# A change to a kernel

A Trainium2 kernel in raw Bass. Each change is traced through the code before it is run; then its result is given, and at the end why.

## The inputs

From the reference program:

~~~python
kernel_name = 'mk_adaln_d1_jaxref_r4_20a058'
_drawn_inputs = setup_inputs
def setup_inputs(seed: int=0):
    np.random.seed(seed)
    _w = jnp.asarray
    def _L0_attn_setup():
        import jax, jax.numpy as jnp
        import numpy as np
        EPS = 1e-06
        key = jax.random.key(seed)
        ks = jax.random.split(key, 8)
        B, S, D = (4, 512, 256)
        sc = 1.0 / np.sqrt(D)
        return {'x_seq': jax.random.normal(ks[0], (B, S, D), jnp.float32), 'Wq': jax.random.normal(ks[1], (D, D), jnp.float32) * sc, 'bq': jax.random.normal(ks[2], (D,), jnp.float32) * 0.01, 'Wk': jax.random.normal(ks[3], (D, D), jnp.float32) * sc, 'bk': jax.random.normal(ks[4], (D,), jnp.float32) * 0.01, 'Wv': jax.random.normal(ks[5], (D, D), jnp.float32) * sc, 'bv': jax.random.normal(ks[6], (D,), jnp.float32) * 0.01, 'gamma': jnp.float32(0.9)}
    _L0_attn_in = _L0_attn_setup()
    def _L0_ffn_setup():
        import jax, jax.numpy as jnp
        import numpy as np
        D_MODEL, D_FF, N_EXP = (256, 1024, 8)
        key = jax.random.key(seed)
        ks = jax.random.split(key, 8)
        s = lambda fan_in: 1.0 / np.sqrt(fan_in)
        x = jax.random.normal(ks[0], (4, 512, D_MODEL), dtype=jnp.float32)
        Wr = jax.random.uniform(ks[1], (N_EXP, D_MODEL), jnp.float32, -s(D_MODEL), s(D_MODEL))
        br = jax.random.uniform(ks[2], (N_EXP,), jnp.float32, -s(D_MODEL), s(D_MODEL))
        W1 = jax.random.uniform(ks[3], (N_EXP, D_FF, D_MODEL), jnp.float32, -s(D_MODEL), s(D_MODEL))
        b1 = jax.random.uniform(ks[4], (N_EXP, D_FF), jnp.float32, -s(D_MODEL), s(D_MODEL))
        W2 = jax.random.uniform(ks[5], (N_EXP, D_MODEL, D_FF), jnp.float32, -s(D_FF), s(D_FF))
        b2 = jax.random.uniform(ks[6], (N_EXP, D_MODEL), jnp.float32, -s(D_FF), s(D_FF))
        return {'x': x, 'Wr': Wr, 'br': br, 'W1': W1, 'b1': b1, 'W2': W2, 'b2': b2}
    _L0_ffn_in = _L0_ffn_setup()
    _L0_c = _w((lambda *s: np.random.randn(*s).astype(np.float32) * 0.05)(2, 256))
    _L0_wmod = _w((lambda *s: np.random.randn(*s).astype(np.float32) * 0.05)(256, 6 * 256) * 256 ** (-0.5))
    _d = {'L0_attn_x_seq': _L0_attn_in['x_seq'], 'L0_attn_Wq': _L0_attn_in['Wq'], 'L0_attn_bq': _L0_attn_in['bq'], 'L0_attn_Wk': _L0_attn_in['Wk'], 'L0_attn_bk': _L0_attn_in['bk'], 'L0_attn_Wv': _L0_attn_in['Wv'], 'L0_attn_bv': _L0_attn_in['bv'], 'L0_attn_gamma': _L0_attn_in['gamma'], 'L0_ffn_Wr': _L0_ffn_in['Wr'], 'L0_ffn_br': _L0_ffn_in['br'], 'L0_ffn_W1': _L0_ffn_in['W1'], 'L0_ffn_b1': _L0_ffn_in['b1'], 'L0_ffn_W2': _L0_ffn_in['W2'], 'L0_ffn_b2': _L0_ffn_in['b2'], 'L0_c': _L0_c, 'L0_wmod': _L0_wmod}
    _x0 = _d['L0_attn_x_seq']
    _d['L0_attn_x_seq'] = jax.random.normal(jax.random.fold_in(jax.random.key(seed), 1), (2, 2048, 256), dtype=_x0.dtype)
    del _x0
    return _d
def setup_inputs(seed=0):
    import zlib
    import numpy as np
    out = dict(_drawn_inputs(seed))
    spreads = {}
    factors = {'L0_attn_Wq': 5.674,
     'L0_attn_bq': 8.0,
     'L0_attn_Wk': 4.985,
     'L0_attn_bk': 8.0,
     'L0_attn_bv': 8.0,
     'L0_ffn_br': 3.467,
     'L0_ffn_b1': 8.0,
     'L0_ffn_b2': 8.0}
    for name, (base, spread) in spreads.items():
        noise = np.random.default_rng([zlib.crc32(name.encode()), seed]).standard_normal(out[name].shape)
        drawn = base * np.exp(spread * noise) if base else spread * noise
        out[name] = jnp.asarray(drawn.astype(out[name].dtype))
    for name, factor in factors.items():
        out[name] = (out[name] * factor).astype(out[name].dtype)
    return out
~~~

## The kernel

This version passes the check below. Parts that the changes do not touch are left out, as marked.

~~~python
from contextlib import ExitStack
import numpy as np
import concourse.bass as bass
from concourse import mybir
F32 = mybir.dt.float32
F16 = mybir.dt.float16
I32 = mybir.dt.int32
ALU = mybir.AluOpType
ACT = mybir.ActivationFunctionType
AX_X, AX_XY = mybir.AxisListType.X, mybir.AxisListType.XY
P = 128
B, S, D = 2, 2048, 256
DK = D // P
NE, F = 8, 1024
FK = F // P
NTOK = B * S
NCH = NTOK // P
NT = NCH + NE - 1
# ... lines 19 to 28 left out
for _name, _n in (("ident", P), ("before", P), ("ones", P), ("slot_no", P), ("tile_no", NT), ("weight8", NE),
# ... lines 30 to 43 left out
def constants():
# ... lines 45 to 53 left out
    put("tile_no", np.arange(NT)[None, :])
# ... lines 55 to 59 left out
def need(eng, sem, count):
    if isinstance(count, int) and count <= 0:
        return
    eng.wait_ge(sem, count)
# ... lines 64 to 83 left out
AHEAD = 2
# ... lines 85 to 91 left out
def build(nc, x, wqkv, wv_rows, bqkv, gamma, wr, brb, w_raw, b1, b2b, c_t, wmod, consts, out):
    rows = nc.dram_tensor("token_rows", [NTOK, 2 * D], F32, kind="Internal").ap()
    with ExitStack() as ctx:
        def sb(name, shape, dt=F32):
            return ctx.enter_context(nc.sbuf_tensor(name, shape, dt))
        def sem(name):
            return ctx.enter_context(nc.semaphore(name))
        bank = {n: ctx.enter_context(nc.psum_tensor(f"ps_{n}", [P, 512], F32))
                for n in ("o0", "o1", "qk", "va", "x", "k")}
# ... lines 101 to 116 left out
        b1_sb = sb("b1_sb", [P, NE, FK])
        b2_sb = sb("b2_sb", [P, NE, D])
# ... lines 119 to 126 left out
        slot_token = sb("slot_token", [P, NT], I32)
        slot_late = sb("slot_late", [P, NT])
        slot_early = sb("slot_early", [P, NT])
        tile_matrix = sb("tile_matrix", [P, NT], I32)
# ... lines 131 to 163 left out
        tok = cut(8, 2 * D)
        hid = cut(FK, P)
        done_rows = cut(4, D)
        gate_now = cut(4, D)
        gate_part = cut(2, D)
        tok_s = cut(4, DK * P)
        hid_s = cut(2, FK * P)
        consts_now = cut(8, FK + 2)
        assert at[0] <= 11360
        tile_consts = sb("tile_consts", [P, NE, FK + 2])
        tok_parts = tok_s.bitcast(F16).rearrange("p r (i k t) -> p r i k t", i=2, k=DK)
        hid_parts = hid_s.bitcast(F16).rearrange("p r (i f t) -> p r i f t", i=2, f=FK)
# ... lines 176 to 206 left out
        den_eps, head_bits = scales[:, 12:13], scales[:, 13:14]
        scale_qk = sb("scale_qk", [P, DK, B])
        squares = gate_b.bitcast(F16)
        c16 = sb("c16", [P, 3 * P + NT + NCH], F16)
        code16 = c16[:, 3 * P + NT:3 * P + NT + NCH]
        before_less_all16, ones16 = c16[:, 0:P], c16[:, P:2 * P]
        slot_no16, tile_no16 = c16[:, 2 * P:3 * P], c16[:, 3 * P:3 * P + NT]
        def con(name):
            a, b = COLS[name]
            return cst[:, a:b]
        ident = con("ident")
        s_const, s_x = sem("constants_landed"), [sem(f"x_landed_{b}") for b in range(4)]
        s_cmod = [sem(f"wmod_part_landed_{i}") for i in range(3)]
        s_gamma, s_wqkv, s_misc, s_b2 = (sem("gamma_landed"), sem("wqkv_landed"), sem("biases_landed"),
                                         sem("b2_landed"))
        s_floor = sem("w_floors_ready")
        s_filler = sem("filler_cleared")
        s_hot, s_minus, s_numbers, s_distance, s_act_bits, s_tokens = map(sem, (
            "tiles_hot", "minus_slot_ready", "token_numbers_ready", "slot_distance_ready",
            "last_slots_hot", "slot_tokens_ready"))
        s_wr = sem("wr_landed")
        s_qkm, s_qks, s_ss, s_wvm, s_wvs, s_sv, s_whq, s_whv, s_hhs, s_decayed = map(sem, (
            "qk_bound_lane", "qk_bound_all", "qk_scale_ready", "v_bound_lane", "v_bound_all", "v_scale_ready",
            "qk_weights_hi", "v_weights_hi", "h_hi_ready", "decay_scaled"))
        s_late, s_bias_v = sem("late_setup_done"), sem("bias_v_ready")
        s_gat, s_vb, s_rows, s_rows_sb, s_gbt, s_gbrow, s_gb_sb = map(sem, (
            "gate_a_ready", "v_bias_gated", "mod_rows_done", "mod_rows_ready", "gate_b_ready", "gate_b_rows_done",
            "gate_b_rows_ready"))
        s_wraw, s_c = sem("w_raw_landed"), sem("c_landed")
        s_piece = sem("w_sums_cleared")
# ... lines 237 to 242 stand in the diff
            "b1_max_lane", "x_scale_step", "x_scale_ready",
            "consts16_ready", "hid_hi_ready", "hid_lo_ready", "tok_hi_ready", "tok_lo_ready"))
        s_tx = sem("tokens_transposed")
        s_cexp, s_csilu, s_modt, s_modt_ready = (sem("c_exp_ready"), sem("c_silu_ready"), sem("mod_t_done"),
                                                 sem("mod_t_ready"))
        s_garow, s_u, s_usum, s_gu, s_wvx, s_wvb, s_wqk = map(sem, (
            "gate_a_rows_done", "router_scaled", "router_sums_done", "router_gated",
            "router_through_v_done", "v_weights_ready", "qk_weights_ready"))
        s_bqkp, s_bqk, s_vbias, s_setup_read, s_wvr = map(sem, (
            "qk_bias_done", "qk_bias_ready", "v_bias_done", "setup_banks_read", "wv_rows_landed"))
        s_xe = sem("x_routed_ready")
        s_setup = sem("setup_step")
        s_pow = sem("power_step")
        s_marks = sem("marks")
        s_decay, s_init = sem("decay_ready"), sem("state_cleared")
        (s_st1, s_mv1, s_rs1s, s_rs1, s_xn1, s_xt, s_ht) = map(sem, (
            "stats1", "mean_var1", "rstd1_step", "rstd1", "xn1_ready", "x_transposed", "h_t_ready"))
        (s_qkp, s_vp, s_q, s_k, s_qg, s_v) = map(sem, (
            "qk_projected", "v_projected", "q_ready", "k_ready", "qg_ready", "v_ready"))
        (s_kx, s_kg, s_sc, s_att) = map(sem, ("k_transposed", "kg_ready", "scores_done", "att_ready"))
        (s_o, s_kv, s_state, s_den, s_rden, s_x1) = map(sem, (
            "attended_done", "kv_done", "state_ready", "den_ready", "rden_ready", "x1_ready"))
        (s_st2, s_mv2, s_rs2s, s_rs2, s_xn2, s_h2s, s_h2) = map(sem, (
            "stats2", "mean_var2", "rstd2_step", "rstd2", "xn2_ready", "h2_step", "h2_ready"))
        s_lgr = sem("logits_ready")
        s_sx = [sem(f"x1_stored_{b}") for b in range(B)]
        s_sh = [sem(f"h2_stored_{b}") for b in range(B)]
        s_route, s_chosen, s_rank, s_bits, s_ids, s_routed = map(sem, (
            "route_step", "chosen_ready", "ranks_done", "slots_hot", "ids_done", "routed"))
        s_in = [sem(f"tokens_gathered_{r}") for r in range(8)]
        s_out = [sem(f"rows_scattered_{r}") for r in range(4)]
        (s_idx, s_prep, s_hp, s_ha, s_hd, s_hx, s_hta, s_htd, s_y, s_ys, s_done) = map(sem, (
            "tokens_cleared", "tile_constants_step",
            "hidden_done", "hidden_ready_act", "hidden_ready_dve", "hidden_transposed", "hid_t_ready_act",
            "hid_t_ready_dve", "y_done", "y_step", "rows_done"))
        scratch = arena[:, 8 * 2 * D:11360]
        chosen16 = sb("chosen16", [P, NCH * NE], F16)[:]
        within = sb("within_expert", [P, NE * NCH], F16)
        pick = sb("pick", [P, NCH * (NE + 2)])
        top, best = pick[:, 0:NCH], pick[:, NCH:2 * NCH]
        hot = pick[:, 2 * NCH:NCH * (NE + 2)].rearrange("p (n e) -> p n e", e=NE)
        chosen_ne = chosen16.rearrange("p (e n) -> p n e", e=NE)
        minus_slot = scratch[:, 3392 + NCH * NT // 2:3392 + NCH * NT // 2 + NCH]
        distance = scratch[:, 6144:7168].bitcast(F16).rearrange("p (n s) -> p n s", s=P)
        in_tile = scratch[:, 2112:2112 + NCH * NT // 2].bitcast(F16).rearrange("p (n t) -> p n t", t=NT)
        in_slot = scratch[:, 4096:4096 + NCH * P // 2].bitcast(F16).rearrange("p (n s) -> p n s", s=P)
        block = ctx.enter_context(nc.Block())
        def att_item(k, u, lag):
            return item(k, u, lag, B, NCH)
        def ffn_item(k, u, lag):
            return item(k, u, lag, FFN[0], NT)
        def alone(eng, *waits):
            for w, c in waits:
                need(eng, w, c)
                eng.sem_inc(s_marks, 1)
        def matrix_at(k, lag):
            m = k - lag
            return m if not isinstance(m, int) or 0 <= m < NM else None
        def squared(m):
            return m + 1 + (HALVES - 1) * max(m + 1 - LANDS, 0)
        def landing(m):
            return (m + STAGES - 1 - (NM - 1) % STAGES) % STAGES + NM + 1 - STAGES
        def piece(v, i):
            return v[:, i * (MW // PIECES):(i + 1) * (MW // PIECES)]
        def raw_piece(m, i):
            return piece(raw_w[:, bass.ds(landing(m), 1), :].rearrange("p a c -> p (a c)"), i)
        def part_piece(m, part, i):
            return piece(w[:, bass.ds(m, 1), part, :].rearrange("p a c -> p (a c)"), i)
        def tile_t(n):
            return bank[("x", "kv0")[n % 2]][:, 0:DK * P]
        def load_matrix(eng, m):
            alone(eng, (s_wraw, 16 * m), (s_wlo, m - STAGES + 1))
            eng.dma_start(raw_w[:, bass.ds(landing(m), 1), :].rearrange("p a c -> p (a c)"),
                          w_raw[bass.ds(m, 1)].rearrange("a p c -> p (a c)")).then_inc(s_wraw, 16)
        def token_row(g, r):
            return r * S + g * P
        @block.sync
        def _(sp):
            sp.dma_start(c_sb, c_t).then_inc(s_c, 16)
            def slot(k, u):
                if it := att_item(k, u, LOAD):
                    n, g, r = it
                    alone(sp, (s_x[n % 4], n // 4 * 16), (s_x1, n - 7))
                    sp.dma_start(x_sb[:, r, g % 4, 0:D],
                                 x[bass.ds(token_row(g, r), P), :]).then_inc(s_x[n % 4], 16)
                    if n == 1:
                        sp.dma_start(cst[:], consts).then_inc(s_const, 16)
                        sp.dma_start(wqkv_sb, wqkv).then_inc(s_wqkv, 16)
                        sp.dma_start(bqkv_sb[:], bqkv).then_inc(s_wqkv, 16)
                        sp.dma_start(wr_sb[:], wr).then_inc(s_wr, 16)
                    if n == 3:
                        sp.dma_start(br_sb[:], brb).then_inc(s_misc, 16)
                        sp.dma_start(b1_sb[:], b1).then_inc(s_misc, 16)
                        sp.dma_start(wv_rows_sb, wv_rows).then_inc(s_wvr, 16)
                if (k, u) in FIRST_LOADS:
                    if k < 0:
                        sp.wait_ge(s_wqkv, 32)
                    load_matrix(sp, FIRST_LOADS.index((k, u)))
                if u == 0 and STAGES - 1 <= k < NM - 1:
                    load_matrix(sp, k + 1)
                if it := att_item(k, u, ATTEND):
                    n, g, r = it
                    alone(sp, (s_sx[r], g * 16), (s_x1, n + 1))
                    sp.dma_start(rows[bass.ds(token_row(g, r), P), 0:D], x1_sb[:, r, g % 2, 0:D]).then_inc(s_sx[r], 16)
                if isinstance(k, int) and (k, u) == (1, 0):
                    sp.dma_start(b2_sb[:], b2b).then_inc(s_b2, 16)
                if it := att_item(k, u, NORM2):
                    n, g, r = it
                    alone(sp, (s_sh[r], g * 16), (s_h2, n + 1))
                    sp.dma_start(rows[bass.ds(token_row(g, r), P), D:2 * D], h2[:, r, :]).then_inc(s_sh[r], 16)
            slots(sp, *ATT, slot)
        @block.gpsimd
        def _(pool):
# ... lines 356 to 358 left out
            def inverse_deviations(j, s_mv, mv, rs, s_step, s_ready):
                q = j % 2
                pool.wait_ge(s_mv, 2 * j + 2)
                pool.tensor_tensor(rs[:, q, :, 0], mv[:, q, :, 1], fixed[:, 1:2].to_broadcast([P, B]),
                                   ALU.add).then_inc(s_step, 1)
# ... lines 364 to 371 left out
            for i, value in enumerate((-0.5, LN_EPS)):
                pool.memset(fixed[:, i:i + 1], value).then_inc(s_init, 1)
            pool.wait_ge(s_init, INIT)
            def slot(k, u):
# ... lines 376 to 383 left out
                if it := att_item(k, u, NORM2):
# ... lines 385 to 393 left out
                    pool.tensor_tensor(h2[:, r, :], xn2[:, r, :], shift_b[:, r, :], ALU.add).then_inc(s_h2, 1)
# ... lines 395 to 412 left out
            pool.tensor_tensor(in_tile[:, by_act:NCH, :], in_tile[:, by_act:NCH, :],
                               code16[:, by_act:NCH].unsqueeze(2).to_broadcast([P, ACT_CHUNKS, NT]),
                               ALU.mult).then_inc(s_numbers, 1)
            pool.wait_ge(s_wscale, NM)
            of_scale = w_scale[:].rearrange("p (e a) -> p e a", a=2)
            of_unscale = w_unscale[:].rearrange("p (e a) -> p e a", a=2)
            pool.tensor_tensor(tile_consts[:, :, 0:FK], b1_sb[:], of_scale[:, :, 1:2].to_broadcast([P, NE, FK]),
                               ALU.mult).then_inc(s_prep, 1)
            pool.tensor_tensor(tile_consts[:, :, FK:FK + 1], of_unscale[:, :, 0:1], of_unscale[:, :, 1:2],
                               ALU.mult).then_inc(s_prep, 1)
            pool.memset(tile_consts[:, :, FK + 1:FK + 2], 0.0).then_inc(s_prep, 1)
            pool.wait_ge(s_prep, 3)
            pool.tensor_tensor(tile_consts[:, :, 0:FK], tile_consts[:, :, 0:FK],
                               hid_unit.unsqueeze(2).to_broadcast([P, NE, FK]), ALU.mult).then_inc(s_prep, 1)
            pool.tensor_tensor(tile_consts[:, :, FK:FK + 1], tile_consts[:, :, FK:FK + 1],
                               y_unit.unsqueeze(2).to_broadcast([P, NE, 1]), ALU.mult).then_inc(s_prep, 1)
            pool.wait_ge(s_prep, 5)
            pool.wait_ge(s_tokens, 1)
            def slot(k, u):
                done, ahead = ffn_item(k, u, 1), ffn_item(k, u, -6)
                if ahead:
                    n, g, r = ahead
                    need(pool, s_done, n - 7)
                    need(pool, s_in[r], 16 * g)
                    pool.indirect_dma_start(tok[:, r, :], None, rows,
                                            bass.IndirectOffsetOnAxis(slot_token[:, n:n + 1], 0),
                                            bounds_check=NTOK - 1, oob_is_err=False).then_inc(s_in[r], 16)
                    if n == 0:
                        pool.wait_ge(s_routed, 1)
                    m = pool.value_load(tile_matrix[0:1, n:n + 1], min_val=0, max_val=NM - 2)
                    consts_of = tile_consts[:].rearrange("p e (a f) -> p (e a) f", a=2)[:, bass.ds(m, 2), :]
# ... lines 444 to 453 stand in the diff
                                            done_rows[:, r % 4, :], None, bounds_check=NTOK - 1,
                                            oob_is_err=False).then_inc(s_out[n % 4], 16)
            slots(pool, *FFN, slot)
            for r in range(4):
                pool.wait_ge(s_out[r], 16 * ((NT + 3 - r) // 4))
        @block.scalar
        def _(act):
            act.dma_start(gamma_sb, gamma).then_inc(s_gamma, 16)
            for i, (a, b) in enumerate(((0, 2 * D), (2 * D, 5 * D), (5 * D, 6 * D))):
                act.dma_start(wmod_sb[:, :, a:b], wmod[:, :, a:b]).then_inc(s_cmod[i], 16)
            act.wait_ge(s_c, 16)
            act.activation(c_exp, c_sb, ACT.Exp, scale=-1.0).then_inc(s_cexp, 1)
            def square_matrix(k):
                if (m := matrix_at(k, MAX)) is None:
                    return
                act.wait_ge(s_wraw, 16 * (m + 1))
                if m == 0:
                    act.wait_ge(s_piece, 1)
                if m < LANDS:
                    act.activation(w[:, m, 0, :], raw_w[:, landing(m), :], ACT.Square,
                                   accum_out=w_piece[:, m, 0:1]).then_inc(s_wboth, 1)
                    return
                for i in range(HALVES):
                    need(act, s_wboth, squared(m - 1) + i)
                    half = raw_w[:, landing(m), i * (MW // HALVES):(i + 1) * (MW // HALVES)]
                    act.activation(squares, half.rearrange("p (b c) -> p b c", b=B), ACT.Square,
                                   accum_out=w_piece[:, m, i:i + 1]).then_inc(s_wboth, 1)
            def hi_piece(k, u, j, last=False):
                if (m := matrix_at(k, HI)) is not None:
                    if isinstance(m, int) and (m == NM - 1) != last:
# ... lines 484 to 489 left out
                    act.activation(part_piece(m, 0, i), raw_piece(m, i), ACT.Copy,
                                   scale=w_scale[:, bass.ds(m, 1)]).then_inc(s_whi, 1)
            def slot(k, u):
                if it := att_item(k, u, SCORE):
# ... lines 494 to 501 left out
                    if n == 0:
                        act.wait_ge(s_rows, 1)
                        for b, rows_b in enumerate((shift_b, scale_b)):
# ... lines 505 to 563 left out
            for j in range(ACT_CHUNKS // 8):
                of_batch = slice(8 * j, 8 * j + 8)
# ... lines 566 to 574 left out
            def hidden(n, r, h):
                act.wait_ge(s_hp, 2 * n + h + 1)
                act.wait_ge(s_ready, n + 1)
                need(act, s_hlo, 2 * n + h - 1)
                for f in range(4 * h, 4 * h + 4):
                    last = act.activation(hid[:, f, :], bank[("qk", "va")[h]][:, (f % 4) * P:(f % 4 + 1) * P],
                                          ACT.Relu, bias=consts_now[:, r, f:f + 1], scale=HID_SCALE)
                last.then_inc(s_ha, 1)
            def hidden_hi(n, r, h):
                act.wait_ge(s_ha, 2 * n + h + 1)
                need(act, s_y, n - 1)
                act.activation(hid_parts[:, r % 2, 0, 4 * h:4 * h + 4, :], hid[:, 4 * h:4 * h + 4, :],
                               ACT.Copy).then_inc(s_hhi, 1)
            def early_gate(n):
                need(act, s_gate, n - 1)
# ... lines 590 to 593 left out
            def slot(k, u):
                if (it := ffn_item(k, u, -1)) and it[0] > 0:
                    early_gate(it[0])
                if it := ffn_item(k, u, 0):
# ... lines 598 to 600 left out
                if it := ffn_item(k, u, 0):
                    hidden(it[0], it[2], 1)
                    hidden_hi(it[0], it[2], 1)
            def token_hi(k, u):
                if it := ffn_item(k, u, -AHEAD):
# ... lines 606 to 611 left out
        def _(dve):
# ... lines 613 to 619 left out
            step(dve.tensor_scalar(c_exp, c_exp, 1.0, None, ALU.add))
# ... lines 621 to 627 left out
            def powers():
                dve.wait_ge(s_const, 16)
                dve.wait_ge(s_gamma, 16)
                step(dve.tensor_tensor_scan(decay[:], gamma_sb.to_broadcast([P, P]), con("ident"), 0.0,
                                            ALU.mult, ALU.add))
# ... lines 633 to 648 left out
            def first_mods():
                dve.wait_ge(s_modt, 1)
                dve.tensor_copy(shift_at, mods_of(0, 1))
                dve.tensor_scalar(scale_at, mods_of(1, 2), 1.0, None, ALU.add).then_inc(s_modt_ready, 1)
            def gate(to, raw):
# ... lines 654 to 656 left out
                return dve.scalar_tensor_tensor(to, tiny_sign, -1.0, tiny_mag, ALU.add, ALU.mult)
            def each_expert(by_width):
                return by_width.unsqueeze(3).to_broadcast([P, DK, B, NE])
            def router_scale():
# ... lines 661 to 664 left out
                dve.tensor_scalar(scale_bt, mods_of(4, 5), 1.0, None, ALU.add)
# ... lines 666 to 678 left out
            def power_of_two(largest, scale, whole, back):
                step(dve.tensor_scalar(head_bits.bitcast(I32), largest.bitcast(I32), EXPONENT, None, ALU.bitwise_and))
                step(dve.tensor_scalar(scale.bitcast(I32), head_bits.bitcast(I32), -1.0, float((TOP + 254) * EXP_ONE),
                                       ALU.mult, ALU.add))
                dve.tensor_scalar(back.bitcast(I32), head_bits.bitcast(I32), float(-(TOP + 10) * EXP_ONE), None, ALU.add)
# ... lines 684 to 719 left out
            def router_centre():
                dve.wait_ge(s_usum, 1)
                sums = bank["va"][:, 32:32 + B * NE].rearrange("p (b e) -> p b e", b=B)
                step(dve.scalar_tensor_tensor(u_t[:], sums.unsqueeze(1).to_broadcast([P, DK, B, NE]), -1.0 / D, u_t[:],
                                              ALU.mult, ALU.add))
                dve.wait_ge(s_gat, 1)
                dve.tensor_tensor(gu_t[:], u_t[:], each_expert(gate_at), ALU.mult).then_inc(s_gu, 1)
            def projection_biases():
# ... lines 728 to 730 left out
                step(dve.tensor_tensor(bqk_t[:], sums[:, 0:2 * DK], of_width[:, 0:2 * DK].to_broadcast([P, 2 * DK, B]),
                                       ALU.add))
                dve.tensor_scalar(bqk_t[:], bqk_t[:], qk_all, None, ALU.mult).then_inc(s_bqk, 1)
                step(dve.tensor_tensor(vb_t[:], sums[:, 2 * DK:3 * DK],
                                       of_width[:, 2 * DK:3 * DK].to_broadcast([P, DK, B]), ALU.add))
# ... lines 736 to 753 left out
            def setup_read():
# ... lines 755 to 758 left out
                dve.tensor_tensor(logit_c[:], of_late[:, 0:B * NE].rearrange("p (b e) -> p b e", b=B),
                                  br_sb[:].unsqueeze(1).to_broadcast([P, B, NE]), ALU.add).then_inc(s_setup_read, 1)
# ... lines 761 to 765 left out
            def scale_of(largest, scale, unscale, s_step, base, s_to):
                dve.tensor_scalar(bits.bitcast(I32), largest.bitcast(I32), EXPONENT, None,
                                  ALU.bitwise_and).then_inc(s_step, 1)
                dve.wait_ge(s_step, base + 1)
                dve.tensor_scalar(scale.bitcast(I32), bits.bitcast(I32), -1.0, float((TOP + 254) * EXP_ONE),
                                  ALU.mult, ALU.add)
                dve.tensor_scalar(unscale.bitcast(I32), bits.bitcast(I32), float(-TOP * EXP_ONE), None,
                                  ALU.add).then_inc(s_to, 1)
            def token_scale():
                step(dve.scalar_tensor_tensor(x_most[:, 2:3], x_all[:, 0:1], float(D) ** 0.5, x_all[:, 1:2],
                                              ALU.mult, ALU.add))
# ... lines 777 to 785 left out
                step(dve.scalar_tensor_tensor(w_most, b1_max[:, 0:1], float(P), w_most, ALU.mult, ALU.add))
            def consts16():
                dve.tensor_copy(c16[:, 0:P], con("before"))
                dve.tensor_copy(c16[:, P:2 * P], con("ones"))
                dve.tensor_copy(code16, con("token_code"))
                step(dve.tensor_copy(c16[:, 2 * P:3 * P + NT], cst[:, COLS["slot_no"][0]:COLS["tile_no"][1]]))
            def lo_piece(k, u, j, last=False):
# ... lines 793 to 796 left out
                last = dve.scalar_tensor_tensor(part_piece(m, 1, i), raw_piece(m, i), w_scale[:, bass.ds(m, 1)],
# ... lines 798 to 800 left out
            def scale_matrix(m):
# ... lines 802 to 805 left out
                dve.tensor_scalar(w_scale[:, m:m + 1].bitcast(I32), bits.bitcast(I32), float(-EXP_ONE),
                                  float((TOP + 190) * EXP_ONE), ALU.mult, ALU.add)
                dve.tensor_scalar(w_unscale[:, m:m + 1].bitcast(I32), bits.bitcast(I32), float(EXP_ONE),
                                  float((64 - TOP) * EXP_ONE), ALU.mult, ALU.add).then_inc(s_wscale, 1)
# ... lines 810 to 856 left out
            def slot(k, u):
# ... lines 858 to 861 left out
                if attend:
# ... lines 863 to 865 left out
                    dve.tensor_scalar(den[:, r, 0:1], o[:, DX:DZ], den_eps, None, ALU.add).then_inc(s_den, 1)
# ... lines 867 to 872 left out
                if score:
                    n = score[0]
                    dve.wait_ge(s_sc, n + 1)
                    if u == 1 and (m := matrix_at(k, MAX)) is not None:
                        dve.tensor_reduce(w_most, bank["va"][:, W_AT:W_AT + HALVES + 1], AX_X, ALU.add).then_inc(s_wmax, 1)
                    need(dve, s_o, n - 1)
                    dve.tensor_tensor(att[:, score[2], :], bank["va"][:, DV:DV + P], decay[:], ALU.mult).then_inc(s_att, 1)
                if attend:
# ... lines 881 to 886 left out
                    dve.scalar_tensor_tensor(x1_sb[:, r, q, :], o[:, 0:DX], den[:, r, 1:2], x_sb[:, r, g % 4, :],
                                             ALU.mult, ALU.add).then_inc(s_x1, 1)
                first_mean_var(k, u)
                if attend:
                    n, g, r = attend
                    if n < CARRIED:
                        dve.wait_ge(s_kv, n + 1)
                        dve.scalar_tensor_tensor(state[:, r, :, 0:DZ], state[:, r, :, 0:DZ], power[:, P - 1:P],
                                                 bank_kv[:, :, 0:DZ], ALU.mult, ALU.add).then_inc(s_state, 1)
# ... lines 896 to 903 left out
                if it := att_item(k, u, LOGIT):
# ... lines 905 to 909 left out
                    dve.scalar_tensor_tensor(logits[:, n, :], x1_sb[:, r, g % 2, D:DX], rs2[:, g % 2, r, 1:2],
                                             logit_c[:, r, :], ALU.mult, ALU.add).then_inc(s_lgr, 1)
                if it := att_item(k, u, PROJ):
# ... lines 913 to 920 left out
                    dve.tensor_tensor(v_ext[:, r, 0:DX], bank["va"][:, 0:DX], bias_v[:, r, :], ALU.add).then_inc(s_v, 1)
# ... lines 922 to 950 left out
            late = scratch[:, 1696:1696 + NT * NE].rearrange("p (t e) -> p t e", e=NE)
            tile_f = scratch[:, 2016:2016 + NT]
            token_f, empty_f = scratch[:, 2056:2056 + NT], scratch[:, 640:640 + NT]
# ... lines 954 to 959 left out
            hop(dve.tensor_tensor_scan(upto, within[:], bank["va"][:, 0:NE * NCH], 0.0, ALU.mult, ALU.add))
            hop(dve.tensor_tensor(place, bank["qk"][:, 0:NE * NCH], upto, ALU.add))
            hop(dve.tensor_tensor(place, place, chosen16, ALU.mult))
            hop(dve.tensor_reduce(pos, place.rearrange("p (e n) -> p n e", e=NE), AX_X, ALU.add))
# ... lines 964 to 969 left out
            hop(dve.tensor_scalar(count_i, upto[:, NCH - 1:NE * NCH:NCH], float(P - 1), None, ALU.add))
            hop(dve.tensor_scalar(count_i, count_i, 7, None, ALU.arith_shift_right))
            hop(dve.tensor_copy(full, count_i))
            hop(dve.tensor_tensor_scan(upto_tile, one.to_broadcast([P, NE]), full, 0.0,
                                       ALU.mult, ALU.add))
# ... lines 975 to 978 left out
            hop(dve.tensor_reduce(tile_base, place.rearrange("p (e n) -> p n e", e=NE), AX_X, ALU.add))
            hop(dve.tensor_tensor(pos_tile16, pos_tile, tile_base, ALU.add))
            dve.tensor_tensor(in_tile, pos_tile16.unsqueeze(2).to_broadcast([P, NCH, NT]),
                              tile_no16.unsqueeze(1).to_broadcast([P, NCH, NT]), ALU.is_equal).then_inc(s_hot, 1)
# ... lines 983 to 987 left out
            hop(dve.tensor_tensor(late[:, :, 0:NE - 1], con("tile_no").unsqueeze(2).to_broadcast([P, NT, NE - 1]),
                                  upto_tile[:, 0:NE - 1].unsqueeze(1).to_broadcast([P, NT, NE - 1]), ALU.is_ge))
            hop(dve.tensor_reduce(tile_f, late[:, :, 0:NE - 1], AX_X, ALU.add))
            hop(dve.tensor_scalar(tile_matrix[:], tile_f, 2.0, None, ALU.mult))
            dve.wait_ge(s_ids, 1)
            code = bank["x"][:, 0:NT]
            hop(dve.tensor_scalar(empty_f, code, 0.0, float(NTOK // 2 + 1), ALU.is_equal, ALU.mult))
            hop(dve.scalar_tensor_tensor(token_f, code, 0.0, empty_f, ALU.is_lt, ALU.add))
            dve.scalar_tensor_tensor(slot_token[:], code, float(NTOK // 2 - 1), token_f, ALU.add,
                                     ALU.add).then_inc(s_tokens, 1)
            dve.tensor_scalar(slot_late[:], code, 0.5, None, ALU.is_ge)
            dve.tensor_scalar(slot_early[:], code, 0.0, None, ALU.is_lt).then_inc(s_routed, 1)
            for i in range(PIECES):
                lo_piece(NM + i // 2, 1 - i // 2, i % 2, last=True)
            dve.wait_ge(s_wlo, NM)
            dve.wait_ge(s_idx, 1)
            dve.wait_ge(s_b2, 16)
            dve.wait_ge(s_gb_sb, 1)
            def hidden_lo(n, r, h):
                dve.wait_ge(s_hhi, 2 * n + h + 1)
                dve.tensor_tensor(hid_parts[:, r % 2, 1, 4 * h:4 * h + 4, :], hid[:, 4 * h:4 * h + 4, :],
                                  hid_parts[:, r % 2, 0, 4 * h:4 * h + 4, :], ALU.subtract).then_inc(s_hlo, 1)
            matrix_of = {}
            def last_tile(it):
                return isinstance(it[0], int) and it[0] == NT - 1
            def copy_w1(m, n, i):
                if i == 1:
                    need(dve, s_hp, 2 * n)
                of = w[:, bass.ds(m + 1, 1)].rearrange("p a i (h f) -> p (a i h) f", h=DK)
                now = w1_now.rearrange("p i (h f) -> p (i h) f", h=DK)
                dve.tensor_copy(now[:, :, i * F // 2:(i + 1) * F // 2],
                                of[:, :, i * F // 2:(i + 1) * F // 2]).then_inc(s_w1, 1)
            def matrix_number(n):
                matrix_of[n] = dve.value_load(tile_matrix[0:1, n:n + 1], min_val=0, max_val=NM - 2)
                return matrix_of[n]
            def whole_gate(n):
# ... lines 1024 to 1033 stand in the diff
                    m = matrix_number(it[0])
                    copy_w1(m, it[0], 0)
                    whole_gate(it[0])
                    if cur := ffn_item(k, u, 0):
                        hidden_lo(cur[0], cur[2], 0)
                    copy_w1(m, it[0], 1)
                if it := ffn_item(k, u, -AHEAD):
                    n, g, r = it
                    dve.wait_ge(s_thi, n + 1)
# ... lines 1043 to 1054 stand in the diff
                    dve.scalar_tensor_tensor(done_rows[:, r % 4, :], bank[f"o{n % 2}"][:, 0:D], consts_now[:, r, FK:FK + 1],
                                             b2_of.rearrange("p a d -> p (a d)"), ALU.mult, ALU.add).then_inc(s_ys, 1)
                    dve.wait_ge(s_gate, n + 1)
# ... lines 1058 to 1068 stand in the diff
            def keep_busy(name, count):
                for _ in range(count):
                    pe.matmul(bank[name][:, 0:512], filler[:, 0:P], filler[:], start=True, stop=True)
            pe.wait_ge(s_filler, 1)
            keep_busy("va", 11)
            pe.wait_ge(s_csilu, 1)
            pe.wait_ge(s_cmod[0], 16)
            def wide(out, a, n):
                return out[:, a:a + P].rearrange("p (r n) -> p r n", n=n)
            def again(columns, n):
                return columns.unsqueeze(1).to_broadcast([P, P // n, n])
            def mod_widths(name, i, j, at_m=0):
                for m in range(i * DK, j * DK):
                    for k in range(DK):
                        last = pe.matmul(wide(bank[name], at_m + m * B, B), wmod_sb[:, k, m * P:(m + 1) * P],
                                         again(c_silu[:, k, :], B), start=(k == 0), stop=(k == DK - 1))
                last.then_inc(s_modt, 1)
            def each_lane(column):
                return column.to_broadcast([P, P])
            def rows_of_width(out, by_width):
                for b in range(B):
                    for c in range(DK):
                        last = pe.matmul(out[:, b, c * P:(c + 1) * P], each_lane(by_width[:, c, b:b + 1]), ident,
                                         start=True, stop=True)
                return last
            def both(name):
                return bank[name].rearrange("p (b d) -> p b d", b=B)
            def transpose_x(n, r):
                pe.wait_ge(s_xn1, n + 1)
                need(pe, s_ht, n)
                for h in range(DK):
# ... lines 1100 to 1111 left out
            keep_busy("o1", 5)
# ... lines 1113 to 1118 left out
            keep_busy("o1", 4)
# ... lines 1120 to 1160 left out
            def slot(k, u):
# ... lines 1162 to 1207 left out
                if it := att_item(k, u, PROJ):
# ... lines 1209 to 1215 left out
                    for m in range(2):
                        for c in range(DK):
                            for q, (a, b) in enumerate(PARTS):
# ... lines 1219 to 1222 left out
                    last.then_inc(s_qkp, 1)
                    need(pe, s_wvb, min(n + 1, B))
                    need(pe, s_att, n)
                    need(pe, s_xe, n)
                    for q, (a, b) in enumerate(PARTS):
                        for h in range(DK):
                            last = pe.matmul(bank["va"][:, 0:DV], h_t[:, r, b, h, :], wv_b[:, r, a, h, :],
                                             start=(q == 0 and h == 0), stop=(q == 2 and h == DK - 1))
                    last.then_inc(s_vp, 1)
                if (it := att_item(k, u, XPOSE)) and it[0] > 0:
                    transpose_x(it[0], it[2])
                if (k, u) == (0, 0):
                    setup_rows()
            slots(pe, *ATT, slot)
            pe.wait_ge(s_chosen, 1)
            pe.matmul(bank["qk"][:, 0:NE * NCH], before_less_all16, chosen16, start=True, stop=True)
            pe.matmul(bank["va"][:, 0:NE * NCH], ones16, chosen16, start=True, stop=True).then_inc(s_rank, 1)
            pe.wait_ge(s_gbt, 1)
            pe.wait_ge(s_x1, NCH)
            rows_of_width(both("o0"), gate_bt).then_inc(s_gbrow, 1)
            pe.wait_ge(s_kg, CARRIED)
            keep_busy("k", 30)
            pe.wait_ge(s_hot, 1)
            for n in range(NCH):
                if n == NCH - ACT_CHUNKS:
                    pe.wait_ge(s_numbers, 1)
                if n >= NCH - ACT_CHUNKS and n % 8 == 0:
                    pe.wait_ge(s_act_bits, (n - NCH + ACT_CHUNKS) // 8 + 1)
                elif n % 8 == 0:
                    pe.wait_ge(s_bits, n // 8 + 1)
# ... lines 1253 to 1259 stand in the diff
                need(pe, s_tlo, n - 1)
# ... lines 1261 to 1269 stand in the diff
                if it := ffn_item(k, u, 0):
                    n, g, r = it
                    pe.wait_ge(s_tlo, n + 1)
                    for i, name in enumerate(("qk", "va")):
                        pe.wait_ge(s_w1, 2 * n + i + 1)
                        need(pe, s_ha, 2 * n + i - 1)
                        for f in range(4 * i, 4 * i + 4):
                            for q, (a, b) in enumerate(parts):
                                for h in range(DK):
                                    at_w = h * F + f * P
                                    last = pe.matmul(bank[name][:, (f % 4) * P:(f % 4 + 1) * P],
# ... lines 1281 to 1293 stand in the diff
                        for q, (a, b) in enumerate(parts):
                            last = pe.matmul(bank[f"o{n % 2}"][:, 0:D], hid_parts[:, r % 2, b, f, :],
                                             w[:, bass.ds(m, 1), a, f * D:(f + 1) * D].rearrange("p a d -> p (a d)"),
                                             start=(f == 0 and q == 0), stop=(f == FK - 1 and q == 2))
                    last.then_inc(s_y, 1)
            slots(pe, *FFN, slot)
def kernel(L0_attn_x_seq, L0_attn_Wq, L0_attn_bq, L0_attn_Wk, L0_attn_bk, L0_attn_Wv, L0_attn_bv, L0_attn_gamma,
           L0_ffn_Wr, L0_ffn_br, L0_ffn_W1, L0_ffn_b1, L0_ffn_W2, L0_ffn_b2, L0_c, L0_wmod):
    import concourse.bacc as bacc
    from concourse.bass_utils import run_bass_kernel_spmd
    def by_width(a):
        a = np.asarray(a)
        return np.moveaxis(a.reshape(*a.shape[:-1], -1, P), -1, 0)
    def rows_of(a, shape):
        return np.broadcast_to(np.asarray(a).reshape(1, -1), (P, int(np.prod(shape)))).reshape(P, *shape)
    qkv = np.stack([np.asarray(w) for w in (L0_attn_Wq, L0_attn_Wk, L0_attn_Wv)])
    consts = constants()
    laid = {
        "x": np.asarray(L0_attn_x_seq).reshape(NTOK, D),
        "wqkv": by_width(qkv).transpose(0, 1, 3, 2),
        "wv_rows": np.asarray(L0_attn_Wv).reshape(DK, P, D).transpose(1, 0, 2),
        "bqkv": by_width(np.stack([np.asarray(L0_attn_bq), np.asarray(L0_attn_bk), np.asarray(L0_attn_bv)])),
        "gamma": rows_of(L0_attn_gamma, (1,)),
        "wr": by_width(L0_ffn_Wr).transpose(0, 2, 1),
        "brb": rows_of(L0_ffn_br, (NE,)),
        "w_raw": np.stack([
            by_width(L0_ffn_W2).transpose(1, 0, 3, 2).reshape(NE, P, MW),
            by_width(L0_ffn_W1).transpose(1, 0, 3, 2).reshape(NE, P, MW),
        ], 1).reshape(NM, P, MW),
        "b1": by_width(L0_ffn_b1),
# ... lines 1324 to 1338 left out
~~~

## The check

Each version is built for the chip and then run in the instruction-level simulator with its race detector on. The run must end, and the outputs must be finite and agree with the reference within bounds. A version can fail by a data race, a semaphore race, a deadlock, NaN or inf, wrong values, a read of memory that it has not written, or a refusal by the build. The simulator fills memory that was never written with NaN and refuses most reads of bytes that still belong to an earlier tile.

## Change 1, to the kernel above

~~~diff
--- before.py
+++ after.py
@@ -237,6 +237,7 @@
         (s_wboth, s_wmax, s_wbits, s_wscale, s_whi, s_wlo) = map(sem, (
             "w_max_lane", "w_max_all", "w_scale_step", "w_scale_ready", "w_hi_ready", "w_lo_ready"))
         s_ready = sem("tile_constants_all_ready")
+        s_half, s_last = sem("last_tile_half_gated"), sem("last_tile_half_done")
         s_w1 = sem("w1_half_copied")
         s_gpart, s_gate = sem("gate_part_ready"), sem("gate_ready")
         s_bound, s_xstep, s_xscale, s_c16, s_hhi, s_hlo, s_thi, s_tlo = map(sem, (
@@ -444,10 +445,12 @@
                     pool.tensor_copy(consts_now[:, r, :], consts_of.rearrange("p a f -> p (a f)")).then_inc(s_ready, 1)
                 if done:
                     n, g, r = done
-                    pool.wait_ge(s_ys, 2 * n + 2)
                     if n < NT - 1:
+                        pool.wait_ge(s_ys, 2 * n + 2)
                         pool.tensor_tensor(done_rows[:, r % 4, :], done_rows[:, r % 4, :], tok[:, r, 0:D],
                                            ALU.add).then_inc(s_done, 1)
+                    else:
+                        pool.wait_ge(s_last, 1)
                     pool.wait_ge(s_done, n + 1)
                     need(pool, s_out[n % 4], 16 * (n // 4))
                     pool.indirect_dma_start(out, bass.IndirectOffsetOnAxis(slot_token[:, n:n + 1], 0),
@@ -1024,10 +1027,31 @@
                 dve.wait_ge(s_gpart, n + 1)
                 dve.scalar_tensor_tensor(gate_now[:, n % 4, :], gate_b[:, 1, :], slot_late[:, n:n + 1],
                                          gate_part[:, n % 2, :], ALU.mult, ALU.add).then_inc(s_gate, 1)
+            def last_tile_rows(n, g, r):
+                rows_now, base = done_rows[:, r % 4, :], tok[:, r, 0:D]
+                need(dve, s_out[r % 4], 16 * (2 * g + r // 4))
+                dve.wait_ge(s_in[r], 16 * (g + 1))
+                b2_of = b2_sb[:].rearrange("p e (a d) -> p (e a) d", a=2)[:, bass.ds(matrix_of[n], 2), :]
+                dve.wait_ge(s_gate, n + 1)
+                dve.tensor_tensor(rows_now, b2_of.rearrange("p a d -> p (a d)"), gate_now[:, r % 4, :],
+                                  ALU.mult).then_inc(s_ys, 1)
+                dve.wait_ge(s_ys, 2 * n + 1)
+                dve.tensor_tensor(base, base, rows_now, ALU.add).then_inc(s_ys, 1)
+                dve.wait_ge(s_ys, 2 * n + 2)
+                for c in range(DK):
+                    of_half = slice(c * P, (c + 1) * P)
+                    dve.wait_ge(s_y, n + 1 + c)
+                    dve.scalar_tensor_tensor(rows_now[:, of_half], bank[f"o{n % 2}"][:, of_half],
+                                             consts_now[:, r, FK:FK + 1], gate_now[:, r % 4, of_half], ALU.mult,
+                                             ALU.mult).then_inc(s_half, 1)
+                    dve.wait_ge(s_half, c + 1)
+                    if c == DK - 1:
+                        dve.wait_ge(s_done, n)
+                    last = dve.tensor_tensor(rows_now[:, of_half], rows_now[:, of_half], base[:, of_half], ALU.add)
+                    last.then_inc(s_last, 1) if c < DK - 1 else last.then_inc(s_done, 1)
             m = matrix_number(0)
             copy_w1(m, 0, 0)
             copy_w1(m, 0, 1)
-            whole_gate(0)
             def slot(k, u):
                 if (it := ffn_item(k, u, -1)) and it[0] > 0:
                     alone(dve, (s_hp, 2 * it[0] - 1))
@@ -1043,12 +1067,17 @@
                     dve.scalar_tensor_tensor(tok_parts[:, r % 4, 1], tile_t(n).rearrange("p (k t) -> p k t", k=DK),
                                              x_scale, tok_parts[:, r % 4, 0], ALU.mult,
                                              ALU.subtract).then_inc(s_tlo, 1)
+                    if n == 0:
+                        whole_gate(0)
                 if it := ffn_item(k, u, 0):
                     if last_tile(it):
                         hidden_lo(it[0], it[2], 0)
                     hidden_lo(it[0], it[2], 1)
                 if it := ffn_item(k, u, 1):
                     n, g, r = it
+                    if n == NT - 1:
+                        last_tile_rows(n, g, r)
+                        return
                     alone(dve, (s_out[r % 4], 16 * (2 * g + r // 4)), (s_y, n + 1))
                     m = matrix_of[n]
                     b2_of = b2_sb[:].rearrange("p e (a d) -> p (e a) d", a=2)[:, bass.ds(m, 2), :]
@@ -1058,11 +1087,6 @@
                     dve.wait_ge(s_ys, 2 * n + 1)
                     dve.tensor_tensor(done_rows[:, r % 4, :], done_rows[:, r % 4, :], gate_now[:, r % 4, :],
                                       ALU.mult).then_inc(s_ys, 1)
-                    if n == NT - 1:
-                        dve.wait_ge(s_ys, 2 * n + 2)
-                        dve.wait_ge(s_done, n)
-                        dve.tensor_tensor(done_rows[:, r % 4, :], done_rows[:, r % 4, :], tok[:, r, 0:D],
-                                          ALU.add).then_inc(s_done, 1)
             slots(dve, *FFN, slot)
         @block.tensor
         def _(pe):
@@ -1253,7 +1277,7 @@
                 last = pe.matmul(bank["x"][:, 0:NT], in_slot[:, n, :], in_tile[:, n], start=(n == 0),
                                  stop=(n == NCH - 1))
             last.then_inc(s_ids, 1)
-            keep_busy("k", 22)
+            keep_busy("k", 27)
             pe.wait_ge(s_routed, 1)
             def transpose_tokens(n, g, r):
                 pe.wait_ge(s_in[r], 16 * (g + 1))
@@ -1261,9 +1285,20 @@
                 for h in range(DK):
                     last = pe.transpose(tile_t(n)[:, h * P:(h + 1) * P], tok[:, r, D + h * P:D + (h + 1) * P], ident)
                 last.then_inc(s_tx, 1)
-            for n in range(AHEAD):
-                transpose_tokens(n, 0, n)
+            transpose_tokens(0, 0, 0)
+            keep_busy("k", 6)
             pe.wait_ge(s_wlo, NM)
+            def last_rows(n, r, m):
+                for c in range(DK):
+                    for f in range(FK):
+                        if c == 0 and f == FK // 2:
+                            pe.wait_ge(s_hlo, 2 * n + 2)
+                        for q, (a, b) in enumerate(parts):
+                            at_w = f * D + c * P
+                            last = pe.matmul(bank[f"o{n % 2}"][:, c * P:(c + 1) * P], hid_parts[:, r % 2, b, f, :],
+                                             w[:, bass.ds(m, 1), a, at_w:at_w + P].rearrange("p a d -> p (a d)"),
+                                             start=(f == 0 and q == 0), stop=(f == FK - 1 and q == 2))
+                    last.then_inc(s_y, 1)
             parts = ((0, 0), (0, 1), (1, 0))
             matrix_of = {0: pe.value_load(tile_matrix[0:1, 0:1], min_val=0, max_val=NM - 2)}
             def slot(k, u):
@@ -1281,13 +1316,18 @@
                                                      w1_now[:, a, at_w:at_w + P], tok_parts[:, r % 4, b, h, :],
                                                      start=(q == 0 and h == 0), stop=(q == 2 and h == DK - 1))
                         last.then_inc(s_hp, 1)
-                        if i == 0 and (ahead := ffn_item(k, u, -AHEAD)):
+                        if i == 0 and n == 0:
+                            transpose_tokens(1, 0, 1)
+                        elif (i == 0 or n == 0) and (ahead := ffn_item(k, u, -AHEAD)):
                             transpose_tokens(*ahead)
                 if it := ffn_item(k, u, 1):
                     n, g, r = it
-                    pe.wait_ge(s_hlo, 2 * n + 2)
+                    pe.wait_ge(s_hlo, 2 * n + 2 - (n == NT - 1))
                     need(pe, s_ys, 2 * n - 3)
                     m = matrix_of[n]
+                    if n == NT - 1:
+                        last_rows(n, r, m)
+                        return
                     for f in range(FK):
                         if f == FK // 2 and n + 1 < NT:
                             matrix_of[n + 1] = pe.value_load(tile_matrix[0:1, n + 1:n + 2], min_val=0, max_val=NM - 2)
~~~

### Trace

1. The diff, hunk by hunk.
   - New semaphores `s_half` and `s_last`.
   - Pool: the `s_ys` wait is kept only for n < NT-1. The last tile waits `s_last` 1, then `s_done` n+1.
   - DVE: new `last_tile_rows`, touching `done_rows`, `tok`, `b2_sb`, `gate_now`, `consts_now` and PSUM bank `o{n%2}`. `whole_gate(0)` leaves the prologue.
   - DVE slot: `whole_gate(0)` now follows token 0's low part. The last tile returns early.
   - DVE: the old last-tile add of `tok` is removed.
   - PE: `keep_busy("k", 22)` becomes 27. Only token 0 is transposed before the loop, with six more fillers in bank `k`. New `last_rows` computes the output in two column halves.
   - PE slot: transpose 1 follows the first half of tile 0, and transpose 2 follows its second half. The last tile's `s_hlo` wait drops by one.

2. Numbers. NCH = 32 and NT = 39, so the last n is 38. `tok` has eight slots, giving g = 4, r = 6 and r % 4 = 2. Its PSUM bank is `o0`, since 38 % 2 = 0. That bank is allocated as `[P, 512]` F32: 2048 bytes per partition, exactly one bank.

3. Can moving transpose 1 deadlock the start?
   - PE transposes 0 into `x`. ACT makes the high part and DVE the low part, so `s_tlo` reaches 1. The two `copy_w1` calls stand before the slots.
   - PE tile 0 waits `s_tlo` 1 and `s_w1` 1, and `need(pe, s_ha, -1)` vanishes. Its first half gives `s_hp` 1, and then transpose 1 goes into `kv0`.
   - DVE's token 1 waits `s_thi` 2, which that transpose feeds. PE did not need DVE's token 1 to reach this point.
   - PE's second half needs `s_w1` 2, already issued, and `s_ha` 0. Then transpose 2 needs `s_tlo` 1, already met, before it reuses `x`.
   - DVE's preparation for tile 1 waits `s_hp` 1 and later 2; both come without token 2.
   No cycle shows in the printed lines. At n = 1, `transpose_tokens(*ahead)` takes token 3 after i = 0, so none is skipped or repeated.

4. Is `gate_now[:, 0]` ready after the `whole_gate(0)` move? It is written after `s_tlo` 1, and tile 0's consumer in the lag-1 block still has `dve.wait_ge(s_gate, n + 1)`. Its producer `s_gpart` comes from ACT's early gate; the call for n = 0 is in left-out lines. The wait on it now comes later than before, so DVE holds less back ahead of it.

5. Middle trip, n = 20. Pool waits `s_ys` 42, adds, increments `s_done` to 21, then waits 21. PE waits `s_hlo` 42 and `s_ys` 37, the first reader of tile 18's bank. These are unchanged.

6. Last tile, SBUF side on DVE.
   - `s_out[2]` is waited at 16·(8+1) = 144: scatters 2, 6, ..., 34 are nine, so the slot's previous contents have left.
   - `s_in[6]` is waited at 80: tiles 6, 14, 22, 30, 38 are five gathers. The in-place add touches `tok[:, 6, 0:D]`; the PE transpose reads columns from D up.
   - `s_gate` 39 precedes the read of `gate_now[:, 2]`.
   - `rows_now` = b2·gate raises `s_ys` to 77, which is waited. `base += rows_now` raises it to 78, also waited before `rows_now` is overwritten.
   - Each half's product raises `s_half` to c+1, which is waited before the add reads it. The VectorE page's warning that a same-engine read after a write needs a semaphore is met.
   - The result is psum·unit·gate + b2·gate + tok, algebraically the old result.

7. Can Pool scatter half a row set? Add c = 0 increments `s_last` to 1, and Pool waits for it. Add c = 1 increments `s_done` only after waiting 38, so it goes from 38 to 39, which Pool waits. Both halves are complete before the scatter. Pool's earlier 38 increments do not depend on `s_last`, so there is no cycle, and no different increment can satisfy either wait.

8. Last tile on PE: does the weaker `s_hlo` wait expose an unfinished half? 2·38+2-1 = 77 covers chunks f = 0..3. At c = 0, f = 4, `pe.wait_ge(s_hlo, 2 * n + 2)` waits 78. DVE issues both low parts before `last_tile_rows`. The weight slice `f * D + c * P` of width 128 stays inside f's 256 columns. `need(pe, s_ys, 73)` still covers tile 36's read of `o0`.

9. Accumulation flags: does the second `start=True` spoil half 0? The c = 1 group opens after the last c = 0 matmul, and the PSUM rule is that the first matmul clears bits, not data. Half 0 accumulates no more, so its values stand.

10. Now the bank while the halves overlap. PE ends c = 0 with `last.then_inc(s_y, 1)`: `s_y` becomes 39. It goes directly to c = 1, where the only conditional wait (`c == 0 and f == FK // 2`) does not apply. PE thus issues 8·3 = 24 matmuls to `bank["o0"][:, 128:256]` with no wait on DVE.
    DVE at c = 0 executes `dve.wait_ge(s_y, n + 1 + c)`, which is 39, and then reads `bank["o0"][:, 0:128]` on all 128 partitions. Is that read ordered against the 24 writes? `s_half` and `s_last` are waited only by DVE and Pool. `s_y` 40 orders just the second read. So nothing holds PE until the first read is done, and nothing holds DVE until PE has finished.

11. Do disjoint columns rescue it? The Trainium skill's PSUM page says that a TensorE write and a VectorE access to one bank and 32-partition quadrant at once raise a collision even at disjoint columns; readers mostly get wrong data and the hardware does not arbitrate. Both accesses cover all four quadrants of one bank. The window is wide: 24 matmuls of 128 columns at about 56 ns warm come to roughly 1.3 µs, while DVE's read can begin as soon as 39 arrives. If DVE is late with the b2 work, the overlap could shrink, but no line makes that an order.

12. How does other printed code treat such a bank? Before projecting into `bank["va"][:, 0:DV]`, PE has `need(pe, s_att, n)`, though DVE's `att` read covers `va[:, DV:DV + P]`, disjoint columns. An ordering there separates two engines in one bank; `last_rows` has no counterpart. In the old last tile the whole of `o0` finished before `s_y` 39, so the split creates the exposure.

13. Remaining places. The extra fillers write only bank `k` and read `filler`, adding no wait. `scalar_tensor_tensor` has one PSUM tensor, one SBUF tensor and a `[P, 1]` scalar, which is legal. The early returns skip only the ordinary final-tile block. Two more semaphores bring those allocated in the printed lines to 150, against the 256 on the core, of which some are reserved.

14. Weighing. Handshakes, counts and values hold in the printed lines. The one fault is the unordered PE write and DVE read in bank `o0` for tile 38, present on every run's final tile. The forecast is a PSUM bank conflict; the doubt is whether the detector compares whole banks or only the disjoint bytes.

Verdict before the run: it fails with a data race (chance of passing: 27 in 100).

### Result

The version failed with a data race.

~~~text
PsumBankConflict: PSUM bank conflict (core 0): DVE READ(ps_o0) and the earlier PE WRITE(ps_o0) both use PSUM bank 0, partitions 0-31, and nothing orders them: the earlier instruction is PE instruction #4408 and engine DVE is only synchronized with PE instructions through #4396.
Prior Instruction I-16972 :  PE Matmult out=[dt.float32@ps_o0_set+128:[[512, 128], [1, 128]]] in=[dt.float16@w_set:R[PE_tmp_16970][[69632, 128], [1, 128]], dt.float16@arena_set+17792:[[22720, 128], [1, 128]]] start_tensor_calc=False stop_tensor_calc=False tile_size=(128, 128) tile_position=(0, 0) 
Current Instruction I-7457 : DVE TensorScalarPtr wait:S[y_done]>=39 out=[dt.float32@arena_set+5632:[[11360, 128], [1, 128]]] in=[dt.float32@ps_o0_set:[[512, 128], [1, 128]], dt.float32@arena_set+10820:[[11360, 128], [1, 1]], dt.float32@arena_set+6656:[[11360, 128], [1, 128]]] op0=AluOpType.mult reverse0=False op1=AluOpType.mult reverse1=False apply_transpose=False is_tensor_scalar_addr=False is_scalar_tensor_tensor=True is_tensor_tensor_scan=False negate_second_output=False  update:S[last_tile_half_gated]++1
~~~

## Trying a fix

Step 10 found this fault. The waiting DVE `scalar_tensor_tensor` on `y_done` 39 reads `ps_o0` columns 0 to 127, while PE instruction #4408 writes at `ps_o0_set+128`, the c = 1 half, with PE known only through #4396. The halves need separate banks: `o1` serves, once `s_ys` 75 shows tile 37's read of it done.

~~~diff
--- before.py
+++ after.py
@@ -1042,5 +1042,5 @@
                     of_half = slice(c * P, (c + 1) * P)
                     dve.wait_ge(s_y, n + 1 + c)
-                    dve.scalar_tensor_tensor(rows_now[:, of_half], bank[f"o{n % 2}"][:, of_half],
+                    dve.scalar_tensor_tensor(rows_now[:, of_half], bank[f"o{(n + c) % 2}"][:, of_half],
                                              consts_now[:, r, FK:FK + 1], gate_now[:, r % 4, of_half], ALU.mult,
                                              ALU.mult).then_inc(s_half, 1)
@@ -1291,4 +1291,6 @@
             def last_rows(n, r, m):
                 for c in range(DK):
+                    if c == 1:
+                        pe.wait_ge(s_ys, 2 * n - 1)
                     for f in range(FK):
                         if c == 0 and f == FK // 2:
@@ -1296,5 +1298,5 @@
                         for q, (a, b) in enumerate(parts):
                             at_w = f * D + c * P
-                            last = pe.matmul(bank[f"o{n % 2}"][:, c * P:(c + 1) * P], hid_parts[:, r % 2, b, f, :],
+                            last = pe.matmul(bank[f"o{(n + c) % 2}"][:, c * P:(c + 1) * P], hid_parts[:, r % 2, b, f, :],
                                              w[:, bass.ds(m, 1), a, at_w:at_w + P].rearrange("p a d -> p (a d)"),
                                              start=(f == 0 and q == 0), stop=(f == FK - 1 and q == 2))
~~~

Half 0 stays in `o0` and half 1 goes to `o1`, so DVE reads one bank while PE fills the other. `s_y` 39 and 40 order each read after its own writes. The new wait for `s_ys` 75 needs only DVE's tile 37 product, which rests on `s_y` 38 and not on the last tile, so no cycle appears. No memory is added. The remaining risk is a second fault in the moved transposes or left-out lines that the first one hid. Chance of passing: 88 in 100.

The patched version passed the check.

The run confirms, in the simulator only since the patched version was not run on a chip, that the halves in `o0` and `o1` cure the conflict, with the moved transposes kept. The forecast's "needs only" and "not on the last tile" are false: DVE issues tile 38's `hidden_lo` parts before tile 37's block. PE's earlier matmuls feed those, so no cycle follows. Given up: PE's second half now waits for tile 37's product, an order that reusing `o1` needs.

## Why change 1 failed

The rule is the Trainium skill's, on its PSUM page: two engines in one bank and 32-partition quadrant at the same time collide, even at disjoint columns. Before the change, `s_y` rose for the last tile only after its whole output stood in `o0`, and PE wrote nothing there afterwards.

On a chip, the page reports PSUM_COLLISION, status 1004, and mostly wrong data for the reader when the accesses overlap in time.

The trace in hindsight. The forecast was right, by the right cause: step 10 decided it and step 11 supplied the rule. Rechecked: slot 6, bank `o0`, `s_out` 144, `s_in` 80, `s_ys` 77 and 78, `s_hlo` 77, and 24 × 56 ns, about 1.3 µs, all hold. The result settles step 14's doubt: the detector compares banks, since the reported column ranges are disjoint. Steps 3 and 4 leaned partly on left-out ACT lines; the patched version, which keeps those moves, ran to the end with them.

To carry over. When an output that one engine wrote whole before signalling is split into parts signalled separately, check that the reader of an early part and the writer of the next, on another engine, use different PSUM banks or different 32-partition quadrants, or are ordered; disjoint columns do not suffice.
